# A change to a kernel

A Trainium2 kernel in raw Bass. Each change is traced through the code before it is run; then its result is given, and at the end why.

## The inputs

From the reference program:

~~~python
kernel_name = 'mk_seq_preln_d1_jaxref_r8_60f580'
_drawn_inputs = setup_inputs
def setup_inputs(seed: int=0):
    np.random.seed(seed)
    _w = jnp.asarray
    def _L0_attn_setup():
        import jax, jax.numpy as jnp
        import numpy as np
        DIM = 128
        H = 16
        HD = DIM // H
        BS = 64
        SPARSITY = 0.95
        SCALE = HD ** (-0.5)
        key = jax.random.key(seed)
        k1, k2, k3 = jax.random.split(key, 3)
        B, N = (2, 256)
        x = jax.random.normal(k1, (B, N, DIM), jnp.float32)
        qkv_w = jax.random.normal(k2, (3 * DIM, DIM), jnp.float32) * DIM ** (-0.5)
        proj_w = jax.random.normal(k3, (DIM, DIM), jnp.float32) * DIM ** (-0.5)
        proj_b = jnp.zeros((DIM,), jnp.float32)
        return {'x': x, 'qkv_w': qkv_w, 'proj_w': proj_w, 'proj_b': proj_b}
    _L0_attn_in = _L0_attn_setup()
    def _L0_ffn_setup():
        import jax, jax.numpy as jnp
        import numpy as np
        B, S, D, H, E, K = (4, 256, 128, 512, 4, 2)
        key = jax.random.key(seed)
        ks = jax.random.split(key, 7)
        s1 = 1.0 / np.sqrt(D)
        s2 = 1.0 / np.sqrt(H)
        return {'x': jax.random.normal(ks[0], (B, S, D), jnp.float32), 'w1': jax.random.uniform(ks[1], (E, D, H), jnp.float32, -s1, s1), 'b1': jax.random.uniform(ks[2], (E, H), jnp.float32, -s1, s1), 'w2': jax.random.uniform(ks[3], (E, H, D), jnp.float32, -s2, s2), 'b2': jax.random.uniform(ks[4], (E, D), jnp.float32, -s2, s2), 'wr': jax.random.uniform(ks[5], (D, E), jnp.float32, -s1, s1), 'br': jax.random.uniform(ks[6], (E,), jnp.float32, -s1, s1)}
    _L0_ffn_in = _L0_ffn_setup()
    _d = {'L0_attn_x': _L0_attn_in['x'], 'L0_attn_qkv_w': _L0_attn_in['qkv_w'], 'L0_attn_proj_w': _L0_attn_in['proj_w'], 'L0_attn_proj_b': _L0_attn_in['proj_b'], 'L0_ffn_w1': _L0_ffn_in['w1'], 'L0_ffn_b1': _L0_ffn_in['b1'], 'L0_ffn_w2': _L0_ffn_in['w2'], 'L0_ffn_b2': _L0_ffn_in['b2'], 'L0_ffn_wr': _L0_ffn_in['wr'], 'L0_ffn_br': _L0_ffn_in['br']}
    _x0 = _d['L0_attn_x']
    _d['L0_attn_x'] = jax.random.normal(jax.random.fold_in(jax.random.key(seed), 1), (16, 512, 128), dtype=_x0.dtype)
    del _x0
    return _d
def setup_inputs(seed=0):
    import zlib
    import numpy as np
    out = dict(_drawn_inputs(seed))
    spreads = {'L0_attn_proj_b': (0.0, 0.1)}
    factors = {}
    for name, (base, spread) in spreads.items():
        noise = np.random.default_rng([zlib.crc32(name.encode()), seed]).standard_normal(out[name].shape)
        drawn = base * np.exp(spread * noise) if base else spread * noise
        out[name] = jnp.asarray(drawn.astype(out[name].dtype))
    for name, factor in factors.items():
        out[name] = (out[name] * factor).astype(out[name].dtype)
    return out
~~~

## The kernel

This version passes the check below. Parts that the changes do not touch are left out, as marked.

~~~python
from contextlib import ExitStack
import numpy as np
import concourse.bass as bass
from concourse import mybir
F32 = mybir.dt.float32
F32R = mybir.dt.float32r
BF16 = mybir.dt.bfloat16
U32 = mybir.dt.uint32
U16 = mybir.dt.uint16
ALU = mybir.AluOpType
ACT = mybir.ActivationFunctionType
AXX = mybir.AxisListType.X
# ... lines 13 to 16 left out
BS = 64
M = N // BS
# ... lines 19 to 27 left out
KEYS = 2 * BS
PLANES = 3
KP = HQ * HD * PLANES
LOW, HIGH, VALUE = range(3)
# ... lines 32 to 39 left out
        self.full, self.free, self.at = full, free, {}
    def next(self, *use):
        self.at[use] = len(self.at) + 1
# ... lines 43 to 49 left out
def layer(nc, x, wqkv_t, wproj_t, proj_b, w1, b1_t, w2, b2, wr, br, ident, head_sum,
          head_one, block_rank, row_mine, row_base, expert_before, expert_rows, own_block, head_mask,
          query_rows, key_rows, out):
    with ExitStack() as ctx:
# ... lines 54 to 57 left out
        def sem(name):
            return ctx.enter_context(nc.semaphore(name))
# ... lines 60 to 90 left out
        qhi, qlo = qpair[:, 0, :], qpair[:, 1, :]
        qdiag = [sb(f"qdiag{i}", [KP, QUADS, HQ, N // 2], F32R) for i in range(2)]
        stage = sb("stage", [P, M, 3, BS], F32R)
        keys = [sb(f"keys{i}", [KP, M, QUADS, KEYS], F32R) for i in range(2)]
        vals = [sb(f"vals{i}", [P, M, KEYS]) for i in range(2)]
        qsum = sb("qsum", [P, M])
        ksum = sb("ksum", [P, M])
# ... lines 98 to 105 left out
        index = [sb(f"index{i}", [P, 1], U32) for i in range(2)]
# ... lines 107 to 118 left out
        mv2 = sb("mv2", [P, T, 2])
        veps2 = sb("veps2", [P, T])
        rstd2 = sb("rstd2", [P, T])
# ... lines 122 to 126 left out
        level, before = sb("level", [P, T, E, E]), sb("before", [P, T, E, E])
        earlier = sb("earlier", [P, T, E, E])
# ... lines 129 to 151 left out
        qtab = [nc.dram_tensor(f"q_table{i}", [P * PLANES, N], F32, kind="Internal").ap() for i in range(2)]
        constant = nc.dram_tensor("constant", [E, D], F32, kind="Internal").ap()
        s_ps = [ps(f"s_ps{i}", [P, 2 * N]) for i in range(2)]
        o_ps = ps("o_ps", [P, HQ, P])
# ... lines 156 to 166 stand in the diff
        bank_a, bank_v, bank_y = (Bank(sem(f"{n}_full"), sem(f"{n}_free")) for n in "avy")
        banks = {"a": (bank_a, a_ps), "v": (bank_v, v_ps), "y": (bank_y, y_ps)}
        dve_set, bias_hidden, bias_mask, experts_added, w1_copied, w1_split = (
            sem(n) for n in ("dve_set", "bias_hidden", "bias_mask", "experts_added", "w1_copied", "w1_split"))
        constant_out = sem("constant_out")
        mean_done, rstd_done, xpb_done, xn_done, xnhi_done = (
            sem(n) for n in ("mean_done", "rstd_done", "xpb_done", "xn_done", "xnhi_done"))
        veps_done, qk_done, index_done = (sem(n) for n in ("veps_done", "qk_done", "index_done"))
        q_zeroed = [sem(f"q_zeroed{g}") for g in range(2)]
        q_placed = [sem(f"q_placed{g}") for g in range(2)]
        scored, blockmaxed, shifted, exped, weighted_done = (
            sem(n) for n in ("scored", "blockmaxed", "shifted", "exped", "weighted_done"))
        o_copied, o_turned, att_done, k_high = sem("o_copied"), sem("o_turned"), sem("att_done"), sem("k_high")
        mean2_done, rstd2_done, xn2_done, split_hi, split_lo = (
            sem(n) for n in ("mean2_done", "rstd2_done", "xn2_done", "split_hi", "split_lo"))
        logits_less, gexp_done, up_full, gelued = (
            sem(n) for n in ("logits_less", "gexp_done", "up_full", "gelued"))
        gate_done, gates_out, summed = sem("gate_done"), sem("gates_out"), sem("summed")
        gate_in = [sem(f"gate_in{i}") for i in range(NG)]
        dve_step, tie_most, tie_turned = sem("dve_step"), sem("tie_most"), sem("tie_turned")
# ... lines 187 to 193 left out
        def times(b, ring):
            return b // ring + 1
        first = [(idn, ident), (wqkv, wqkv_t), (projb, proj_b)]
        second = [(hsum, head_sum), (rank, block_rank), (mine_of, row_mine), (rbase, row_base), (wproj, wproj_t),
                  (hone[0:HH].bitcast(U16), head_one), (hone[P // 2:P // 2 + HH].bitcast(U16), head_one)]
        heavy = [(w1_landing, w1.rearrange("e d h -> d e h")), (w2s, w2.rearrange("e (c p) d -> p (e c) d", p=P))]
        third = [(b1s, b1_t), (b2s, b2),
                 (earlier, expert_before), (erows, expert_rows),
# ... lines 202 to 208 stand in the diff
            return dram[:, :].rearrange("(n q) (d t s) -> t (q d) n s", q=HQ, d=HD, s=BS)[plane]
        def channels_of(dram):
            return dram[:, :].rearrange("(n h) (d c) -> (h d) n c", n=M, d=HD)
        def values_of(dram):
            return dram[:, :].rearrange("(n h) (d t s) -> t (h d) n s", n=M, d=HD, s=BS)[VALUE]
        def heads_of(ap):
            return ap.rearrange("p (h o) -> p h o", o=1)
        def block_ap(ap):
            return ap.rearrange("p (m s) -> p m s", s=BS)
        def bank_of(*use):
            return next(of for of, _ in banks.values() if use in of.at)
        def home_of(*use):
            return next(place for place in banks.values() if use in place[0].at)
        def pair_at(u):
            return divmod(u // 2, T)
        def tensor(pe):
# ... lines 225 to 238 left out
            def project(b, part, bank="a"):
                of, dst = banks[bank]
                was, part_of = of.next(part, b), slice("qkv".index(part) * D, ("qkv".index(part) + 1) * D)
                if bank != "a":
                    pe.wait_ge(bank_a.free, bank_a.at["xnT", b])
                if was:
                    pe.wait_ge(of.free, was)
                exact(dst[:], wqkvhi[:, part_of], wqkvlo[:, part_of], xnhi[:], xnlo[:]).then_inc(of.full, 1)
# ... lines 247 to 252 left out
            def scores(b, m):
# ... lines 254 to 256 left out
                if m == 0:
                    pe.wait_ge(own_k_in[j], STACKED * times(b, 2))
                if m % HALF == 0:
                    pe.wait_ge(sel_k_in[j][m // HALF], STACKED * times(b, 2))
# ... lines 261 to 264 left out
                for g in range(QUADS):
                    queries = qdiag[m // HALF][:, g, :, m % HALF * BS:(m % HALF + 1) * BS]
                    ins = pe.matmul(s_ps[i][:, g * HQ * BS:(g + 1) * HQ * BS].rearrange("p (h s) -> p h s", s=BS), keys[j][:, m, g, :],
# ... lines 268 to 270 left out
            def values(b, m):
                of, dst = banks["y" if b < 2 else "v"]
                was = of.next("values", b, m)
# ... lines 274 to 280 stand in the diff
                was = bank_v.next("max", b, m)
                pe.wait_ge(blockmaxed, 2 * (b * M + m) + 2)
                pe.wait_ge(bank_v.free, was)
                for k in range(2):
                    ins = pe.transpose(v_ps[:, k * P // 2:(k + 1) * P // 2].bitcast(BF16), rmax[m % 2][:, k, :], idn16[:])
                ins.then_inc(bank_v.full, 1)
            def shift(b, m):
                i = m % 2
                pe.wait_ge(bank_v.free, bank_v.at["max", b, m])
                for h in range(HH):
                    for half in range(2):
                        r = slice(half * P // 2, (half + 1) * P // 2)
                        ins = pe.matmul(s_ps[i][:, half * N + h * BS:half * N + (h + 1) * BS], hone[r, h, :], nmax[i][r, :],
                                        start=False, stop=True, skip_group_check=True)
                ins.then_inc(shifted, 1)
            def weighted(b, m):
# ... lines 297 to 299 left out
                pe.wait_ge(of.free, of.at["values", b, m])
# ... lines 301 to 372 left out
            def c_gates(b):
# ... lines 374 to 376 left out
                pe.transpose(a_ps[0:E * T, 0:P], gate[:].rearrange("p e t -> p (e t)"), idn[:]).then_inc(bank_a.full, 1)
            def c_turn(b, bank="y"):
# ... lines 379 to 381 left out
                pe.wait_ge(summed, (E - 1) * (b + 1))
                for k in range(T):
                    ins = pe.transpose(dst[:, k * P:(k + 1) * P], yT[:, k * P:(k + 1) * P], idn[:])
# ... lines 385 to 391 stand in the diff
                    ins = pe.matmul(y_ps[0:E, 0:D], g1m[:, k // C, k % C, :], w2s[:, k, :], start=(k == 0), stop=(k == UPS - 1))
                ins.then_inc(bank_y.full, 1)
            def bias_sum():
                was = bank_y.next("bias_sum", 0)
                pe.wait_ge(bank_y.free, was)
                pe.wait_ge(dve_set, ONES4)
                pe.matmul(y_ps[0:E, 0:D], ones4[:], cexp, start=True, stop=True).then_inc(bank_y.full, 1)
            def bias_columns():
                pe.wait_ge(bank_y.free, bank_y.next("bias_columns", 0))
                pe.wait_ge(experts_added, 1)
                pe.transpose(y_ps[:, 0:E], mexp, idn[0:E, 0:E]).then_inc(bank_y.full, 1)
            def keep_busy(times):
                pe.wait_ge(sel_out[0], 16)
                pe.wait_ge(bank_y.free, len(bank_y.at))
                for _ in range(times):
                    pe.matmul(y_ps[:, 0:3 * D], wqkvhi[:, 0:D], wqkvhi[:], start=True, stop=True)
            def begin(b):
                scores(b, 0)
                if b >= 1:
                    values(b, 0)
            def early(b):
                for m in range(M):
# ... lines 414 to 417 left out
                    if m + 1 < M and u >= 1:
                        values(b, m + 1)
                    shift(b, m)
                    if u == 0:
                        values(b, m)
                        values(b, m + 1)
                    if u >= 4 and u % 2 == 0:
                        o_columns(*pair_at(u - 4), "y")
                    if u >= 5 and u % 2:
                        o_project(*pair_at(u - 5), "y")
                    if u >= 3 and u % 2:
# ... lines 429 to 437 stand in the diff
                    if b == 1 and m == 6:
                        c_route(0, range(T))
                weighted(b, M - 1)
            pe.wait_ge(weights_in, FIRST)
            a_columns(0)
            pe.wait_ge(dve_set, WQKV_LO)
            project(0, "k", "y")
            project(0, "v", "v")
            project(0, "q")
            pe.wait_ge(attention_in, SECOND)
            a_products(0)
            a_columns(1)
            project(1, "k", "y")
            project(1, "v", "v")
            project(1, "q")
            a_products(1)
            a_columns(2)
# ... lines 455 to 460 stand in the diff
            for k in range(UPS):
                c_up(0, k)
                if k == 0:
# ... lines 464 to 559 left out
            pe.transpose(a_ps[0:1, 0:P], tiemax[:], idn[:]).then_inc(tie_turned, 1)
        def vector(v):
            steps = 0
            def step(ins):
                nonlocal steps
                steps += 1
                ins.then_inc(dve_step, 1)
                return steps
            def mean(src, stat, into, done):
                for k in range(T):
                    ins = v.bn_stats(stat[:, k, :], src[:, k, :])
                v.wait_ge(dve_step, step(ins))
# ... lines 572 to 574 left out
            def rows(src, m_v, rs, dst, done):
                for k in range(T):
                    ins = v.tensor_scalar(dst[:, k, :], src[:, k, :], m_v[:, k, 0:1], rs[:, k:k + 1], ALU.subtract, ALU.mult)
                ins.then_inc(done, 1)
            def a_stats(b):
                v.wait_ge(x_in[b % NX], 16 * times(b, NX))
# ... lines 581 to 586 left out
            def a_columns(b):
                v.wait_ge(xnhi_done, b + 1)
                v.tensor_tensor(xnlo[:], a_ps[:], xnhi[:].bitcast(F32), ALU.subtract).then_inc(bank_a.free, 1)
            def a_q_sum(b):
                v.wait_ge(bank_a.full, bank_a.at["q", b])
                return step(v.tensor_reduce(qsum[:], block_ap(a_ps[:]), AXX, ALU.add))
            def a_q_parts(b):
                if b >= 1:
# ... lines 595 to 600 stand in the diff
                total = step(v.tensor_reduce(ksum[:], kview, AXX, ALU.add))
                v.tensor_tensor(stage[:, :, 0, :], kview, stage[:, :, 1, :].bitcast(F32), ALU.subtract).then_inc(bank_a.free, 1)
                return total
            def a_k(b, bank="a"):
                of, src = banks[bank]
                kview = block_ap(src[:])
# ... lines 607 to 609 left out
                v.tensor_copy(stage[:, :, 1, :], kview).then_inc(k_high, 1)
                total = step(v.tensor_reduce(ksum[:], kview, AXX, ALU.add))
                v.wait_ge(k_high, b + 1)
                v.tensor_tensor(stage[:, :, 0, :], kview, stage[:, :, 1, :].bitcast(F32), ALU.subtract).then_inc(of.free, 1)
                return total
            def a_qk(total):
                v.wait_ge(dve_step, total)
                v.tensor_tensor(qk[:], heads_of(qsum[:]).broadcast_to([P, M, M]),
                                ksum[:].rearrange("p (o n) -> p o n", o=1).broadcast_to([P, M, M]),
                                ALU.mult).then_inc(qk_done, 1)
            def a_select(b):
# ... lines 621 to 625 left out
                v.wait_ge(dve_step, step(v.tensor_reduce(cown[:], crow[:].rearrange("p m n -> p n m"), AXX, ALU.add)))
                v.wait_ge(dve_step, step(v.tensor_reduce(ctop[:], cown[:], AXX, ALU.max)))
                v.wait_ge(dve_step, step(v.tensor_tensor(cties[:], cown[:], ctop[:].broadcast_to([P, M]), ALU.is_ge)))
                tied = step(v.tensor_reduce(ties[:, b:b + 1], cties[:], AXX, ALU.add))
                v.wait_ge(dve_step, step(v.tensor_tensor(crank[:], cties[:], rank[:], ALU.mult)))
                v.wait_ge(dve_step, step(v.tensor_reduce(cbest[:], crank[:], AXX, ALU.max)))
                if b >= 2:
                    v.wait_ge(gathered, 16 * (b - 1))
                v.tensor_scalar(index[j][:], cbest[:], -float(H), rbase[:], ALU.mult, ALU.add).then_inc(index_done, 1)
                return tied
            def block_max(b, m):
                u = b * M + m
                for half in range(2):
                    v.wait_ge(scored, 2 * u + 1 + half)
                    if half == 0 and u >= 2:
                        v.wait_ge(bank_v.full, bank_v.at["max", (u - 2) // M, (u - 2) % M])
# ... lines 642 to 644 left out
            def row_max(b, m):
                u = b * M + m
                v.wait_ge(bank_v.full, bank_v.at["max", b, m])
                if u >= 2:
                    v.wait_ge(shifted, u - 1)
                v.tensor_reduce(nmax[m % 2][:].rearrange("h (b c) -> h b c", b=2),
                                v_ps[:, 0:P].bitcast(BF16).rearrange("h (b g c) -> h b c g", b=2, g=4), AXX, ALU.max,
                                negate=True).then_inc(bank_v.free, 1)
            def o_rows(b, pair):
                n, src = b * T + pair, o_ps[:].rearrange("p a c -> p (a c)")
                if n < EARLY:
                    of, src = home_of("rows", b, pair)
# ... lines 657 to 660 left out
                v.wait_ge(dve_step, step(v.reciprocal(heads_of(rden[:]), heads[:, :, HD:HD + 1])))
                if n >= 1:
                    was = ("att", (n - 1) // T, (n - 1) % T)
                    v.wait_ge(bank_of(*was).full, bank_of(*was).at[was])
                v.tensor_tensor(att[:], heads[:, :, 0:HD], heads_of(rden[:]).broadcast_to([P, H, HD]),
                                ALU.mult).then_inc(of.free if n < EARLY else att_done, 1)
            def o_project(b, pair):
                of, src = home_of("proj", b, pair)
                v.wait_ge(of.full, of.at["proj", b, pair])
                if pair == 0:
                    v.wait_ge(xpb_done, b + 1)
                    if b >= N2:
                        v.wait_ge(out_done[b % N2], 16 * times(b - N2, N2))
# ... lines 674 to 679 left out
            def c_rows(b):
                v.wait_ge(rstd2_done, b + 1)
# ... lines 682 to 693 left out
            def c_logits(b):
# ... lines 695 to 701 left out
                v.tensor_tensor(gexp[:], logit[:], lmax[:].rearrange("p (t o) -> p t o", o=1).broadcast_to([P, T, E]),
                                ALU.subtract).then_inc(logits_less, 1)
# ... lines 704 to 706 left out
                v.wait_ge(dve_step, step(v.tensor_tensor(before[:], before[:], level[:], ALU.max)))
                return step(v.tensor_reduce(beats[:], before[:], AXX, ALU.add))
            def c_gates(b, ranked):
                v.wait_ge(dve_step, ranked)
                v.wait_ge(gexp_done, b + 1)
                v.wait_ge(dve_step, step(v.scalar_tensor_tensor(gexp[:], beats[:], 2.0, gexp[:], ALU.is_lt, ALU.mult)))
                v.wait_ge(dve_step, step(v.tensor_reduce(gsum[:], gexp[:], AXX, ALU.add)))
                v.wait_ge(dve_step, step(v.reciprocal(gsum[:], gsum[:])))
# ... lines 715 to 718 left out
            def c_gates_turned(b):
# ... lines 720 to 722 left out
                v.tensor_copy(gateT[:], a_ps[0:E * T, 0:P]).then_inc(bank_a.free, 1)
            def c_gated(b, e):
                of, i = bank_of("down", b, e), (E * b + e) % NG
                src = next(s for bank, s in banks.values() if bank is of)
                v.wait_ge(of.full, of.at["down", b, e])
                v.wait_ge(gate_in[i], 16 * times(E * b + e, NG))
                if b == 0 and e == 0:
                    v.wait_ge(bank_y.free, bank_y.at["bias_columns", 0])
                if b >= 1 and e == 0:
                    last = bank_of("turned", b - 1)
                    v.wait_ge(last.full, last.at["turned", b - 1])
                dst = yT if e == 0 else gate_cols[i]
                v.scalar_tensor_tensor(dst[:], src[:], mT[:, e:e + 1], gate_cols[i][:], ALU.add, ALU.mult).then_inc(of.free, 1)
            def c_add(b):
                of, i = bank_of("turned", b), b % N2
                src = next(s for bank, s in banks.values() if bank is of)
                v.wait_ge(of.full, of.at["turned", b])
                rows = x2[i][:].rearrange("p t d -> p (t d)")
                v.tensor_tensor(rows, src[:], rows, ALU.add).then_inc(of.free, 1)
            def bias_masked():
                v.wait_ge(bias_hidden, 1)
                v.wait_ge(experts_in, THIRD)
                v.tensor_tensor(g1m[:], erows[:], g1[:].rearrange("p e (c o) -> p e c o", o=1).broadcast_to([P, E, C, E]),
                                ALU.mult).then_inc(bias_mask, 1)
            def bias_out():
                v.wait_ge(bank_y.full, bank_y.at["bias_out", 0])
                v.tensor_tensor(cexp, y_ps[0:E, 0:D], b2s, ALU.add).then_inc(bank_y.free, 1)
            def bias_sum():
                v.wait_ge(bank_y.full, bank_y.at["bias_sum", 0])
                v.tensor_tensor(mexp, y_ps[0:E, 0:D], cexp, ALU.subtract).then_inc(bank_y.free, 1)
                v.wait_ge(bank_y.free, bank_y.at["bias_sum", 0])
# ... lines 754 to 765 left out
            v.wait_ge(weights_in, FIRST)
            v.tensor_copy(wqkvhi[:], wqkv[:]).then_inc(dve_set, 1)
            v.wait_ge(dve_set, WQKV_HI)
            v.tensor_tensor(wqkvlo[:], wqkv[:], wqkvhi[:].bitcast(F32), ALU.subtract).then_inc(dve_set, 1)
# ... lines 770 to 775 left out
            a_q_parts(0)
            v.wait_ge(attention_in, SECOND)
# ... lines 778 to 783 left out
            total = max(total, a_q_sum(1))
            a_qk(total)
            a_q_parts(1)
# ... lines 787 to 789 left out
            bias_masked()
            block_max(0, 0)
            for b in range(2):
# ... lines 793 to 811 stand in the diff
                    if b == 1 and m == 4:
                        c_rows(0)
                    if b == 1 and m == 6:
# ... lines 815 to 830 left out
            for b in range(2, B):
                ahead = b + 1 < B
                for m in range(M):
# ... lines 834 to 846 left out
                    if ahead and m == 2:
                        q_total = a_q_sum(b + 1)
                        a_q_parts(b + 1)
                    if ahead and m == 3:
                        k_total = a_k_low(b + 1)
# ... lines 852 to 888 left out
            v.tensor_reduce(tiemax[:], ties[:], AXX, ALU.max).then_inc(tie_most, 1)
            v.wait_ge(tie_turned, 1)
            v.wait_ge(dve_step, step(v.tensor_reduce(tieall[:], a_ps[0:1, 0:P], AXX, ALU.max)))
            v.tensor_scalar(tieflag[:], tieall[:], 1.5, None, ALU.is_gt)
        def scalar(act):
            def a_columns(b):
# ... lines 895 to 897 left out
                act.copy(xnhi[:], a_ps[:]).then_inc(xnhi_done, 1)
            def a_v(b, bank="a"):
                of, src = banks[bank]
# ... lines 901 to 908 stand in the diff
                act.copy(stage[:, :, 1, :], block_ap(a_ps[:])).then_inc(k_high, 1)
            def values(b, m):
                u = b * M + m
                of, src = home_of("values", b, m)
                act.wait_ge(of.full, of.at["values", b, m])
                if u >= 3:
                    act.wait_ge(weighted_done, u - 2)
                act.copy(vaug[u % 3][:, :, 0:HD], src[:, 0:P].rearrange("p (h d) -> p h d", d=HD)).then_inc(of.free, 1)
# ... lines 917 to 923 left out
            def o_copy(b, pair):
                n = b * T + pair
                act.wait_ge(weighted_done, 2 * n + 2)
                if 1 <= n <= EARLY:
                    was = ("rows", (n - 1) // T, (n - 1) % T)
                    act.wait_ge(bank_of(*was).full, bank_of(*was).at[was])
                elif n >= 1:
                    act.wait_ge(o_turned, n - EARLY)
                act.copy(oT[:].rearrange("p a c -> p (a c)"), o_ps[:].rearrange("p a c -> p (a c)")).then_inc(o_copied, 1)
            def o_columns(b, pair):
                n = b * T + pair
                of, src = home_of("att", b, pair)
                act.wait_ge(of.full, of.at["att", b, pair])
                if n >= 1:
                    was = ("proj", (n - 1) // T, (n - 1) % T)
                    act.wait_ge(bank_of(*was).full, bank_of(*was).at[was])
                act.copy(attT[:], src[:, 0:P]).then_inc(of.free, 1)
            def c_columns(b):
# ... lines 942 to 946 left out
                act.copy(xn2T[:], a_ps[:]).then_inc(bank_a.free, 1)
# ... lines 948 to 965 left out
            act.wait_ge(experts_in, THIRD)
# ... lines 967 to 969 left out
            for b in range(2):
                for m in range(M):
                    u = b * M + m
                    if m + 1 < M and u >= 1:
                        values(b, m + 1)
                    shift_exp(b, m)
                    if u == 0:
                        values(b, m)
                        values(b, m + 1)
                    if m in (2, 4, 6):
# ... lines 980 to 989 stand in the diff
                if b == 0:
                    values(1, 0)
            o_columns(1, T - 2)
            c_logits(0)
            for k in range(UPS):
# ... lines 995 to 997 left out
                if k == 8:
                    act.wait_ge(bank_y.full, bank_y.at["bias_columns", 0])
                    act.copy(mT[:], y_ps[:, 0:E]).then_inc(bank_y.free, 1)
                if k == UP_SPREAD:
                    values(2, 0)
# ... lines 1003 to 1032 left out
        def pool(g):
            inverses = 0
            def inverse(b, m_v, ve, rs, mean_of, done):
                nonlocal inverses
                inverses += 1
                g.wait_ge(mean_of, b + 1)
                g.tensor_scalar(ve[:], m_v[:, :, 1], EPS, None, ALU.add).then_inc(veps_done, 1)
                g.wait_ge(veps_done, inverses)
                g.tensor_tensor(rs[:], ve[:], neg_half[:], ALU.pow).then_inc(done, 1)
# ... lines 1042 to 1046 left out
            def a_select(b):
# ... lines 1048 to 1053 left out
                g.indirect_dma_start(
                    out=selected[:], out_offset=None, in_=table[b][:, :],
                    in_offset=bass.IndirectOffsetOnAxis(ap=index[j][:, 0:1], axis=0)).then_inc(gathered, 16)
            def c_split(b):
                g.wait_ge(split_hi, b + 1)
# ... lines 1059 to 1065 stand in the diff
            def c_sum(b, e):
                of = bank_of("down", b, e)
                g.wait_ge(of.free, of.at["down", b, e])
                if e >= 2:
# ... lines 1070 to 1076 left out
            inverse(0, mv, veps, rstd, mean_done, rstd_done)
            inverse(1, mv, veps, rstd, mean_done, rstd_done)
            zero_q(1)
            g.wait_ge(weights_in, FIRST)
            a_rows(0)
            a_select(0)
            a_rows(1)
            inverse(2, mv, veps, rstd, mean_done, rstd_done)
# ... lines 1085 to 1092 stand in the diff
            split_w1(3)
            inverse(3, mv, veps, rstd, mean_done, rstd_done)
            inverse(1, mv2, veps2, rstd2, mean2_done, rstd2_done)
            for b in range(2, B):
                for m in range(M):
                    if b + 1 < B:
                        if m == 1:
                            a_rows(b + 1)
                        if m == stages[3] + 1:
# ... lines 1102 to 1107 left out
                if b + 2 < B:
                    inverse(b + 2, mv, veps, rstd, mean_done, rstd_done)
                inverse(b, mv2, veps2, rstd2, mean2_done, rstd2_done)
# ... lines 1111 to 1116 left out
        def sync(s):
            def load_x(b):
                i = b % NX
                if b >= NX:
                    of = bank_of("proj", b - NX, T - 1)
                    s.wait_ge(of.free, of.at["proj", b - NX, T - 1])
                s.dma_start(xs[i][:], x[b].rearrange("(t p) d -> p t d", p=P)).then_inc(x_in[i], 16)
# ... lines 1124 to 1137 stand in the diff
                    s.wait_ge(scored, 2 * M * (b - 1))
                for t in range(PLANES):
                    s.dma_start(keys[b % 2][t::PLANES, :, :, 0:BS].bitcast(F32).rearrange("p m g k -> p (m g) k"),
                                key_rows_of(table[b], STACK[t])).then_inc(own_k_in[b % 2], 16)
            def put_q(b):
# ... lines 1143 to 1147 left out
                s.dma_start(into[:, 0, :], qhi.bitcast(F32)).then_inc(q_out, 16)
                s.dma_start(into[:, 1:3, :], qpair[:].bitcast(F32)).then_inc(q_out, 16)
            def place_q(b, half):
                s.wait_ge(q_out, 2 * 16 * (b + 1))
# ... lines 1152 to 1172 left out
            def take_values(b):
                for half in range(2):
                    s.wait_ge(sel_out[half], 16 * (b + 1))
                if b >= 2:
                    of = bank_of("values", b - 2, M - 1)
                    s.wait_ge(of.full, of.at["values", b - 2, M - 1])
                s.dma_start(vals[b % 2][:, :, BS:], values_of(chosen[b])).then_inc(sel_v_in[b % 2], 16)
# ... lines 1180 to 1190 left out
            def take_gate(b, e):
                n = E * b + e
                s.wait_ge(gates_out, 16 * (b + 1))
                if n >= NG:
                    b_was, e_was = divmod(n - NG, E)
                    if e_was == 0:
                        of = bank_of("down", b_was, e_was)
# ... lines 1198 to 1202 left out
            load_x(0)
            load(first, weights_in)
            load_x(1)
# ... lines 1206 to 1212 stand in the diff
            load(third, experts_in)
# ... lines 1214 to 1220 stand in the diff
            take_own(1)
            put_selected(1)
# ... lines 1223 to 1234 stand in the diff
            s.wait_ge(experts_added, 1)
            s.dma_start(constant, mexp).then_inc(constant_out, 16)
            for b in range(1, B):
                if b >= 2 and b + 2 < B:
                    load_x(b + 2)
                if b >= 3:
                    store(b - 3)
# ... lines 1242 to 1248 stand in the diff
                    place_q(b + 1, 1)
                if b >= 1:
                    put_gates(b - 1)
# ... lines 1252 to 1260 left out
            for b in range(B - N2, B):
                s.wait_ge(out_done[b % N2], 16 * times(b, N2))
# ... lines 1263 to 1269 left out
        turn, g_x, g_out = sem("turn"), sem("g_x"), sem("g_out")
# ... lines 1271 to 1297 left out
        def general_tensor(pe):
# ... lines 1299 to 1306 left out
            for n, name in enumerate("qk"):
                part = slice(n * D, (n + 1) * D)
                pe.wait_ge(turn, begins[name,])
                exact(a_ps[:], wqkvhi[:, part], wqkvlo[:, part], xnhi[:], xnlo[:]).then_inc(turn, 1)
# ... lines 1311 to 1316 left out
            pe.matmul(a_ps[:, 0:M * M], hsum[:], qk[:].rearrange("p m n -> p (m n)"), start=True, stop=True).then_inc(turn, 1)
            pe.wait_ge(turn, begins["bias columns",])
            pe.transpose(a_ps[0:M * M, 0:P], ceq[:].rearrange("p m n -> p (m n)"), idn[:]).then_inc(turn, 1)
            for h in range(H):
                for k in range(T):
# ... lines 1322 to 1329 left out
                    pe.wait_ge(turn, begins["values", h, k])
# ... lines 1331 to 1334 left out
            for k in range(T):
                pe.wait_ge(turn, begins["att", k])
                pe.transpose(v_ps[:, 0:P], gatt[:, k, :], idn[:]).then_inc(turn, 1)
                pe.wait_ge(turn, begins["project", k])
# ... lines 1339 to 1359 left out
        def general_vector(v):
# ... lines 1361 to 1378 left out
            v.tensor_tensor(xnlo[:], a_ps[:], xnhi[:].bitcast(F32), ALU.subtract).then_inc(turn, 1)
            for name, total in (("q sum", qsum), ("k sum", ksum)):
                v.wait_ge(turn, begins[name,])
                v.tensor_reduce(total[:], block_ap(a_ps[:]), AXX, ALU.add).then_inc(turn, 1)
            v.wait_ge(turn, begins["qk",])
            v.tensor_tensor(qk[:], heads_of(qsum[:]).broadcast_to([P, M, M]),
                            ksum[:].rearrange("p (o n) -> p o n", o=1).broadcast_to([P, M, M]), ALU.mult).then_inc(turn, 1)
# ... lines 1386 to 1389 left out
            v.tensor_reduce(cmax[:], crow[:], AXX, ALU.max).then_inc(turn, 1)
# ... lines 1391 to 1397 left out
            v.tensor_copy(gbias, a_ps[0:M * M, 0:P]).then_inc(turn, 1)
            for h in range(H):
# ... lines 1400 to 1403 left out
                for k in range(T):
                    v.wait_ge(turn, begins["max", h, k])
                    v.tensor_reduce(gmax[:], s_ps[0][:, 0:N], AXX, ALU.max, negate=True).then_inc(turn, 1)
                    v.wait_ge(turn, begins["scale", h, k])
                    v.tensor_scalar(gmax[:], gmax[:], SCALE, None, ALU.mult).then_inc(turn, 1)
                    v.wait_ge(turn, begins["inverse", h, k])
# ... lines 1410 to 1423 left out
            v.tensor_reduce(lmax[:], logit[:], AXX, ALU.max).then_inc(turn, 1)
# ... lines 1425 to 1431 left out
            v.tensor_tensor(gexp[:], logit[:], lmax[:].rearrange("p (t o) -> p t o", o=1).broadcast_to([P, T, E]),
                            ALU.subtract).then_inc(turn, 1)
# ... lines 1434 to 1438 left out
            v.tensor_reduce(beats[:], before[:], AXX, ALU.add).then_inc(turn, 1)
# ... lines 1440 to 1442 left out
            v.tensor_reduce(gsum[:], gexp[:], AXX, ALU.add).then_inc(turn, 1)
# ... lines 1444 to 1448 left out
            for e in range(E):
                v.wait_ge(turn, begins["constant", e])
                for k in range(T):
                    ins = v.scalar_tensor_tensor(x2[0][:, k, :], gm[:, e * D:(e + 1) * D], gate[:, e, k:k + 1], x2[0][:, k, :],
                                                 ALU.mult, ALU.add)
                ins.then_inc(turn, 1)
            for e in range(E):
                v.wait_ge(turn, begins["add", e])
                for k in range(T):
                    ins = v.scalar_tensor_tensor(x2[0][:, k, :], y_ps[:, k * P:(k + 1) * P], gate[:, e, k:k + 1], x2[0][:, k, :],
# ... lines 1459 to 1485 left out
        def general_pool(g):
            def inverse(names, m_v, ve, rs):
                g.wait_ge(turn, begins[names[0],])
                g.tensor_scalar(ve[:], m_v[:, :, 1], EPS, None, ALU.add).then_inc(turn, 1)
                g.wait_ge(turn, begins[names[1],])
                g.tensor_tensor(rs[:], ve[:], neg_half[:], ALU.pow).then_inc(turn, 1)
# ... lines 1492 to 1561 left out
~~~

## The check

Each version is built for the chip and then run in the instruction-level simulator with its race detector on. The run must end, and the outputs must be finite and agree with the reference within bounds. A version can fail by a data race, a semaphore race, a deadlock, NaN or inf, wrong values, a read of memory that it has not written, or a refusal by the build. The simulator fills memory that was never written with NaN and refuses most reads of bytes that still belong to an earlier tile.

## Change 1, to the kernel above

~~~diff
--- before.py
+++ after.py
@@ -156,11 +156,13 @@
         v_ps = ps("v_ps", [P, N])
         a_ps = ps("a_ps", [P, N])
         y_ps = ps("y_ps", [P, N])
-        weights_in, attention_in, experts_in, heavy_in = (
-            sem(n) for n in ("weights_in", "attention_in", "experts_in", "heavy_in"))
+        weights_in, attention_in, experts_in, heavy_in, w2_in = (
+            sem(n) for n in ("weights_in", "attention_in", "experts_in", "heavy_in", "w2_in"))
         x_in = [sem(f"x_in{i}") for i in range(NX)]
         table_out, q_out = sem("table_out"), sem("q_out")
-        own_k_in, own_v_in, sel_v_in = ([sem(f"{n}{i}") for i in range(2)] for n in ("own_k_in", "own_v_in", "sel_v_in"))
+        q_high, q_summed, own_valued = sem("q_high"), sem("q_summed"), sem("own_valued")
+        own_k_in, sel_v_in = ([sem(f"{n}{i}") for i in range(2)] for n in ("own_k_in", "sel_v_in"))
+        v_staged = sem("v_staged")
         sel_k_in = [[sem(f"sel_k_in{i}{half}") for half in range(2)] for i in range(2)]
         gathered, sel_out = sem("gathered"), [sem(f"sel_out{half}") for half in range(2)]
         out_done = [sem(f"out_done{i}") for i in range(N2)]
@@ -202,7 +204,7 @@
                  (wrs, wr), (brs, br), (own, own_block),
                  (hmask, head_mask)]
         PLACED = HQ * 16
-        FIRST, SECOND, THIRD, HEAVY = 16 * len(first), 16 * len(second), 16 * len(third), 16 * len(heavy)
+        FIRST, SECOND, THIRD = 16 * len(first), 16 * len(second), 16 * len(third)
         STACKED = 16 * PLANES
         stages = (2, 3, 4, 5)
         def key_rows_of(dram, plane):
@@ -274,7 +276,11 @@
                 if was:
                     pe.wait_ge(of.free, was)
                 if m == 0:
-                    pe.wait_ge(own_v_in[b % 2], 16 * times(b, 2))
+                    own_of = bank_of("v", b)
+                    if b == 2:
+                        pe.wait_ge(own_valued, 1)
+                    else:
+                        pe.wait_ge(own_of.free, own_of.at["v", b])
                     pe.wait_ge(sel_v_in[b % 2], 16 * times(b, 2))
                 pe.transpose(dst[:, 0:P], vals[b % 2][:, m, :], idn[:]).then_inc(of.full, 1)
             def row_max(b, m):
@@ -385,7 +391,7 @@
                 ins.then_inc(of.full, 1)
             def bias_out():
                 was = bank_y.next("bias_out", 0)
-                pe.wait_ge(heavy_in, HEAVY)
+                pe.wait_ge(w2_in, 16)
                 pe.wait_ge(bank_y.free, was)
                 pe.wait_ge(bias_mask, 1)
                 for k in range(UPS):
@@ -429,9 +435,9 @@
                         o_rows(*pair_at(u - 3), "v")
                     if m >= 1:
                         weighted(b, m - 1)
-                    if b == 0 and m in stages[:3]:
-                        project(2, "qkv"[stages.index(m)])
-                    if b == 0 and m == stages[3]:
+                    if b == 0 and m in (2, 4):
+                        project(2, "k" if m == 2 else "v")
+                    if b == 0 and m == 6:
                         a_products(2)
                     if b == 1 and m == 5:
                         c_columns(0)
@@ -455,6 +461,7 @@
             keep_busy(10)
             begin(0)
             pe.wait_ge(dve_set, IDN16)
+            project(2, "q")
             early(0)
             begin(1)
             early(1)
@@ -595,6 +602,17 @@
                     v.wait_ge(q_out, 2 * 16 * b)
                 v.wait_ge(dve_step, step(v.tensor_copy(qhi, a_ps[:])))
                 v.tensor_tensor(qlo, a_ps[:], qhi.bitcast(F32), ALU.subtract).then_inc(bank_a.free, 1)
+            def a_q_early(b):
+                v.wait_ge(bank_a.full, bank_a.at["q", b])
+                v.tensor_reduce(qsum[:], block_ap(a_ps[:]), AXX, ALU.add).then_inc(q_summed, 1)
+            def a_q_low(b):
+                v.wait_ge(q_high, 1)
+                v.tensor_tensor(qlo, a_ps[:], qhi.bitcast(F32), ALU.subtract).then_inc(bank_a.free, 1)
+            def a_k_sum(b):
+                v.wait_ge(k_high, b + 1)
+                return step(v.tensor_reduce(ksum[:], block_ap(a_ps[:]), AXX, ALU.add))
+            def a_k_rest(b):
+                v.tensor_tensor(stage[:, :, 0, :], block_ap(a_ps[:]), stage[:, :, 1, :].bitcast(F32), ALU.subtract).then_inc(bank_a.free, 1)
             def a_k_low(b):
                 kview = block_ap(a_ps[:])
                 v.wait_ge(k_high, b + 1)
@@ -793,19 +811,23 @@
                 for m in range(M):
                     u = b * M + m
                     row_max(b, m)
+                    if u == 0:
+                        a_q_early(2)
+                    if u == 2:
+                        a_q_low(2)
+                    if u == 3:
+                        k_total = a_k_sum(2)
+                    if u == 4:
+                        a_k_rest(2)
+                        v.wait_ge(q_summed, 1)
+                        a_qk(k_total)
                     if m + 1 < M:
                         block_max(b, m + 1)
                     if u >= 5 and u % 2:
                         o_project(*pair_at(u - 5))
                     if u >= 3 and u % 2:
                         o_rows(*pair_at(u - 3))
-                    if b == 0 and m == 2:
-                        q_total = a_q_sum(2)
-                        a_q_parts(2)
-                    if b == 0 and m == 3:
-                        k_total = a_k_low(2)
-                        a_qk(max(q_total, k_total))
-                    if b == 0 and m == 5:
+                    if b == 0 and m == 6:
                         tied = a_select(2)
                     if b == 1 and m == 3:
                         c_stats(0)
@@ -901,8 +923,25 @@
                 act.wait_ge(of.full, of.at["v", b])
                 if b >= 1:
                     act.wait_ge(table_out, 16 * b)
-                    act.wait_ge(own_v_in[(b - 1) % 2], 16 * times(b - 1, 2))
-                act.copy(stage[:, :, 2, :].bitcast(F32), block_ap(src[:])).then_inc(of.free, 1)
+                if b == 2:
+                    act.copy(stage[:, :, VALUE, :].bitcast(F32), block_ap(src[:])).then_inc(of.free, 1)
+                    return
+                act.copy(stage[:, :, VALUE, :].bitcast(F32), block_ap(src[:])).then_inc(v_staged, 1)
+                if b > 2:
+                    last = bank_of("values", b - 2, M - 1)
+                    act.wait_ge(last.full, last.at["values", b - 2, M - 1])
+                act.copy(vals[b % 2][:, :, 0:BS], block_ap(src[:])).then_inc(of.free, 1)
+            def own_values(b):
+                of = bank_of("v", b)
+                act.wait_ge(of.free, of.at["v", b])
+                last = bank_of("values", b - 2, M - 1)
+                act.wait_ge(last.full, last.at["values", b - 2, M - 1])
+                act.copy(vals[b % 2][:, :, 0:BS], stage[:, :, VALUE, :].bitcast(F32)).then_inc(own_valued, 1)
+            def a_q_high(b):
+                act.wait_ge(bank_a.full, bank_a.at["q", b])
+                act.wait_ge(q_summed, 1)
+                act.wait_ge(q_out, 2 * 16 * b)
+                act.copy(qhi, a_ps[:]).then_inc(q_high, 1)
             def a_k_high(b):
                 act.wait_ge(bank_a.full, bank_a.at["k", b])
                 act.wait_ge(table_out, 16 * b)
@@ -980,10 +1019,14 @@
                         o_copy(b, (m - 2) // 2)
                     if u >= 4 and u % 2 == 0:
                         o_columns(*pair_at(u - 4))
-                    if b == 0 and m == stages[1]:
+                    if b == 0 and m == 1:
+                        a_q_high(2)
+                    if b == 0 and m == 2:
                         a_k_high(2)
-                    if b == 0 and m == stages[2]:
+                    if b == 0 and m == 4:
                         a_v(2)
+                    if b == 1 and m == 0:
+                        own_values(2)
                     if b == 1 and m == 5:
                         c_columns(0)
                 o_copy(b, T - 1)
@@ -1059,7 +1102,7 @@
                 g.tensor_tensor(xn2lo[:], xn2T[:], xn2hi[:].bitcast(F32), ALU.subtract).then_inc(split_lo, 1)
             def split_w1(e):
                 if e == 0:
-                    g.wait_ge(heavy_in, HEAVY)
+                    g.wait_ge(heavy_in, 16)
                 g.tensor_copy(w1hi[:, e, :], w1_landing[:, e, :]).then_inc(w1_copied, 1)
                 g.wait_ge(w1_copied, e + 1)
                 g.tensor_tensor(w1lo[:, e, :], w1_landing[:, e, :], w1hi[:, e, :].bitcast(F32), ALU.subtract).then_inc(w1_split, 1)
@@ -1085,8 +1128,8 @@
             a_select(1)
             a_rows(2)
             a_select(2)
+            inverse(0, mv2, veps2, rstd2, mean2_done, rstd2_done)
             split_w1(0)
-            inverse(0, mv2, veps2, rstd2, mean2_done, rstd2_done)
             split_w1(1)
             split_w1(2)
             c_split(0)
@@ -1124,14 +1167,14 @@
             def load(arrays, arrived):
                 for dst, src in arrays:
                     s.dma_start(dst if isinstance(dst, bass.AP) else dst[:], src).then_inc(arrived, 16)
-            def put_table(b, of_k, of_v):
+            def put_table(b, of_k):
                 s.wait_ge(of_k.free, of_k.at["k", b])
-                s.wait_ge(of_v.free, of_v.at["v", b])
+                if b == 2:
+                    of_v = bank_of("v", b)
+                    s.wait_ge(of_v.free, of_v.at["v", b])
+                else:
+                    s.wait_ge(v_staged, b + 1 if b < 2 else b)
                 s.dma_start(channels_of(table[b]), stage[:].bitcast(F32).rearrange("p n t s -> p n (t s)")).then_inc(table_out, 16)
-                if b >= 2:
-                    of = bank_of("values", b - 2, M - 1)
-                    s.wait_ge(of.full, of.at["values", b - 2, M - 1])
-                s.dma_start(vals[b % 2][:, :, 0:BS], stage[:, :, VALUE, :].bitcast(F32)).then_inc(own_v_in[b % 2], 16)
             def take_own(b):
                 s.wait_ge(table_out, 16 * (b + 1))
                 if b >= 2:
@@ -1206,7 +1249,7 @@
             s.wait_ge(dve_set, HONE_ZERO)
             load(second, attention_in)
             load_x(2)
-            put_table(0, bank_y, bank_v)
+            put_table(0, bank_y)
             put_q(0)
             take_own(0)
             place_q(0, 0)
@@ -1214,7 +1257,7 @@
             put_selected(0)
             take_keys(0, 0)
             take_values(0)
-            put_table(1, bank_y, bank_v)
+            put_table(1, bank_y)
             take_keys(0, 1)
             place_q(0, 1)
             put_q(1)
@@ -1223,12 +1266,13 @@
             take_selected(1)
             put_q(2)
             place_q(1, 0)
-            put_table(2, bank_a, bank_a)
+            put_table(2, bank_a)
             place_q(1, 1)
-            load(heavy, heavy_in)
+            load(heavy[:1], heavy_in)
             take_own(2)
             put_selected(2)
             take_selected(2)
+            load(heavy[1:], w2_in)
             place_q(2, 0)
             load_x(3)
             place_q(2, 1)
@@ -1242,7 +1286,7 @@
                 if b >= 2 and b + 1 < B:
                     put_q(b + 1)
                     place_q(b + 1, 0)
-                    put_table(b + 1, bank_a, bank_a)
+                    put_table(b + 1, bank_a)
                     take_own(b + 1)
                     put_selected(b + 1)
                     take_selected(b + 1)
~~~

### Trace

1. Hunks in order.
- Semaphores: adds `w2_in`, `q_high`, `q_summed`, `own_valued`, `v_staged`; drops the pair `own_v_in`. Drops the constant `HEAVY`.
- PE `values`: at m=0 the own-value wait becomes `own_valued` (b=2) or bank free of ("v", b).
- PE `bias_out`: waits `w2_in` 16.
- PE `early(0)`: k of batch 2 at m=2, v at m=4, products at m=6; q now sits before `early(0)`.
- DVE: new `a_q_early`, `a_q_low`, `a_k_sum`, `a_k_rest`, at u=0, 2, 3, 4; `a_select(2)` at m=6.
- ACT: `a_v` writes `stage` and `vals`; new `own_values`, `a_q_high`; new places in the loop.
- Pool: `split_w1` waits 16; `inverse(0, mv2…)` goes before `split_w1(0)`.
- SP: `put_table` loses its value DMA and a wait; w1 and w2 load separately.

2. Bank `a` for batch 2: are uses and frees still in one order? PE order is xnT, q, k, v, products. `project` takes `was` from `of.next` and waits `of.free`. Frees come from DVE `a_columns`, then `a_q_low` (qlo), `a_k_rest`, then ACT `a_v(2)`. That matches q, k, v one for one. `project(2, "q")` reads xnhi and xnlo, and the xnlo write is what increments the free count it waits for. The DVE `a_columns(2)` call is in lines left out, before the loop or not is unseen; the printed loop body holds none.

3. q of batch 2, three engines on `a_ps`. DVE `a_q_early` waits `bank_a.full`, reduces, and increments `q_summed`. ACT `a_q_high` waits full, then `q_summed` 1, then `q_out` 64, copies `qhi`, and increments `q_high`. DVE `a_q_low` waits `q_high` 1. ACT and DVE therefore never read the bank together, which the Trainium skill counts as a PSUM collision even for two reads. Could `qlo` overwrite bytes still leaving by `put_q(1)`? `put_q` adds 32 per batch, so 64 means batches 0 and 1 have left, and `q_high` carries that to DVE. The write is ordered.

4. Can the `q_out` 64 wait stall ACT for ever at u=1? SP reaches `put_q(1)` after `take_keys(0, 0)`, `take_values(0)`, `put_table(1)`, `take_keys(0, 1)`, `place_q(0, 1)`. `put_table(1)` needs k free on bank y and `v_staged` 2, both from work issued before the loops. `take_values(0)` needs the gather for batch 0, done by Pool before the loops. Nothing on that list needs ACT past u=1 in the printed lines.

5. Trips by hand.
- u=0: PE has issued q before `early(0)`; DVE does `row_max(0,0)`, `a_q_early`.
- u=1: ACT does `shift_exp(0,1)` (PE `shift(0,1)` precedes), `a_q_high`.
- u=2: DVE does `row_max(0,2)`, then `a_q_low`; PE issues that transpose before `project(2,"k")`, which waits for the free. ACT does `o_copy(0,0)`, needing `weighted_done` 2; PE `weighted(0,1)` precedes the project. Then `a_k_high(2)` with `table_out` 32.
- u=3: DVE `a_k_sum` waits `k_high` 3, the third increment, from ACT at m=2. `o_rows` comes later on DVE, and PE needs its result only at u=4.
- u=4: DVE does `row_max(0,4)`, `a_k_rest`, `a_qk`; PE's transpose precedes `project(2,"v")`. ACT `a_v(2)` ends its m=4 trip.
- u=6: PE `a_products(2)` after weighted(0,5); DVE `block_max(0,7)` needs scores issued before it, then `a_select(2)`.
No cycle shows.

6. `a_qk` operands: `k_total` comes from `a_k_sum`'s `step`, and `dve_step` is waited for. qsum is covered by `q_summed` 1. Does writing `qk` overtake PE's read of batch 1? DVE reads products 1 through bank full in `a_select(1)`; its call is left out, but it must precede for the index of batch 1 that the loop needs.

7. `stage` VALUE. Batches 0, 1: ACT writes it, increments `v_staged` to 1, 2; `put_table` waits `b + 1`. Batch 2: `a_v(2)` returns without `v_staged`, and `put_table(2)` waits `of_v.free`. Batch 3: `a_v(3)` makes it 3 and `put_table(3)` waits `b`, 3. Each later one agrees. Overwrite: `a_v(b)` waits `table_out` 16·b, so the previous table DMA has read it. The dropped `own_v_in` wait guarded only the removed DMA. `own_values(2)` also reads it and increments `own_valued`; PE `values(2, 0)` waits for that before it issues `project(3, "v")`, whose full count `a_v(3)` waits for.

8. `vals[:, :, 0:BS]`. b=0 and b=1 are first writes. b=3 waits values (1, 7) full, so slot 1 has been read; a middle batch likewise. b=2: why not in `a_v(2)`? At b=0, m=4 slot 0 is still read by `values(0, 5..7)`. `own_values(2)` at b=1, m=0 waits ("values", 0, 7) full, issued by PE at m=6 of batch 0. It also waits ("v", 2) free, so its source has landed. PE `values(2, 0)` waits `own_valued` 1. For other b, PE waits the free increment attached to the `vals` copy, the second of the two copies. Shapes are [P, M, BS] on both sides; PSUM to SBUF is legal on ACT and the bytes equal those the DMA moved.

9. Does the removed SP wait on values (0, 7) guard something else? `take_values(2)` keeps its own wait; `take_own` keeps `scored`. The w1 load after `place_q(1, 1)` may now be issued sooner; where `w1_landing` lives is in lines left out, so no finding rests there.

10. w1 and w2. `split_w1(0)` waits 16, met by the only transfer on `heavy_in`; `heavy[:1]` is w1. `bias_out` reads `w2s` after `w2_in` 16. Do the down products read `w2s` before it? Their lines are left out; DVE `c_gated` for (0, 0) waits for `bias_columns`, which follows `bias_out`, and that suggests the PE order. Other uses of `HEAVY` would be unseen. The w2 load follows `take_selected(2)`, whose needs do not include w2.

11. Pool: `inverse(0, mv2…)` waits `mean2_done` 1 from DVE `c_stats(0)` at b=1, m=3. That stage needs no w1 split; `a_select(2)` precedes it, so the gather is not delayed. `veps_done` follows the trace count `inverses`, which follows the call order. `split_w1(0)` feeds the later `c_up`.

12. Later DVE `a_q_parts(3)` writes `qhi` after ACT's write: DVE passed `q_high`, and `q_out` 96 covers the DMA. Ordered.

13. Weighing: no printed line yields a fault. The riskiest new access is ACT's write of `vals[0]` in `own_values(2)`, closed by `act.wait_ge(last.full, last.at["values", b - 2, M - 1])`. Next is `w2s` without the heavy wait in the unseen down products. The forecast is a pass.

Verdict before the run: it passes the check (chance of passing: 83 in 100).

### Result

The version passed the check. It also gave the right result on a Trainium2 chip.

## Why change 1 passed

A near version failed with a data race:

~~~text
PsumBankConflict: PSUM bank conflict (core 0): DVE READ(a_ps) and the earlier Activation READ(a_ps) both use PSUM bank 6, partitions 0-31, and nothing orders them: the earlier instruction is Activation instruction #19 and engine DVE is only synchronized with Activation instructions through #15.
Prior Instruction I-12427 : ACT TensorCopy wait:S[table_out]>=32 out=[dt.float32r@stage_set+64:[[1536, 128], [192, 8], [1, 64]]] in=[dt.float32@a_ps_set:[[512, 128], [1, 512]]]  update:S[k_high]++1
[cut]
~~~

From that version to this one (the hunks that bear on the fault; 5 others are left out):

~~~diff
--- before.py
+++ after.py
@@ -161,5 +161,5 @@
         x_in = [sem(f"x_in{i}") for i in range(NX)]
         table_out, q_out = sem("table_out"), sem("q_out")
-        q_high = sem("q_high")
+        q_high, q_summed, own_valued = sem("q_high"), sem("q_summed"), sem("own_valued")
         own_k_in, sel_v_in = ([sem(f"{n}{i}") for i in range(2)] for n in ("own_k_in", "sel_v_in"))
         v_staged = sem("v_staged")
@@ -600,12 +603,14 @@
                 v.wait_ge(dve_step, step(v.tensor_copy(qhi, a_ps[:])))
                 v.tensor_tensor(qlo, a_ps[:], qhi.bitcast(F32), ALU.subtract).then_inc(bank_a.free, 1)
+            def a_q_early(b):
+                v.wait_ge(bank_a.full, bank_a.at["q", b])
+                v.tensor_reduce(qsum[:], block_ap(a_ps[:]), AXX, ALU.add).then_inc(q_summed, 1)
             def a_q_low(b):
                 v.wait_ge(q_high, 1)
                 v.tensor_tensor(qlo, a_ps[:], qhi.bitcast(F32), ALU.subtract).then_inc(bank_a.free, 1)
             def a_k_sum(b):
-                v.wait_ge(bank_a.full, bank_a.at["k", b])
+                v.wait_ge(k_high, b + 1)
                 return step(v.tensor_reduce(ksum[:], block_ap(a_ps[:]), AXX, ALU.add))
             def a_k_rest(b):
-                v.wait_ge(k_high, b + 1)
                 v.tensor_tensor(stage[:, :, 0, :], block_ap(a_ps[:]), stage[:, :, 1, :].bitcast(F32), ALU.subtract).then_inc(bank_a.free, 1)
             def a_k_low(b):
@@ -918,11 +924,21 @@
                 if b >= 1:
                     act.wait_ge(table_out, 16 * b)
+                if b == 2:
+                    act.copy(stage[:, :, VALUE, :].bitcast(F32), block_ap(src[:])).then_inc(of.free, 1)
+                    return
                 act.copy(stage[:, :, VALUE, :].bitcast(F32), block_ap(src[:])).then_inc(v_staged, 1)
-                if b >= 2:
+                if b > 2:
                     last = bank_of("values", b - 2, M - 1)
                     act.wait_ge(last.full, last.at["values", b - 2, M - 1])
                 act.copy(vals[b % 2][:, :, 0:BS], block_ap(src[:])).then_inc(of.free, 1)
+            def own_values(b):
+                of = bank_of("v", b)
+                act.wait_ge(of.free, of.at["v", b])
+                last = bank_of("values", b - 2, M - 1)
+                act.wait_ge(last.full, last.at["values", b - 2, M - 1])
+                act.copy(vals[b % 2][:, :, 0:BS], stage[:, :, VALUE, :].bitcast(F32)).then_inc(own_valued, 1)
             def a_q_high(b):
                 act.wait_ge(bank_a.full, bank_a.at["q", b])
+                act.wait_ge(q_summed, 1)
                 act.wait_ge(q_out, 2 * 16 * b)
                 act.copy(qhi, a_ps[:]).then_inc(q_high, 1)
~~~

The easiest break was bank `a` during batch 2, where ACT and DVE both read `a_ps` directly, for k as before and now for q too. The skill page on PSUM says two engines on one bank and quadrant collide, two reads included.

For k, `a_k_sum` waits `k_high` at `b + 1`, which is 3 for batch 2; that increment sits on ACT's `act.copy(stage[:, :, 1, :], block_ap(a_ps[:]))`, so DVE reads only after ACT has finished. In the near version `a_k_sum` waited `bank_a.full` instead, and `k_high` came only in `a_k_rest`. Its message shows exactly this: a DVE READ of `a_ps` in bank 6 unordered with an ACT READ whose instruction I-12427 updates `k_high`. The message as shown does not print the DVE instruction; of DVE's two reads of k in the near version, only the `ksum` reduce did not wait for `k_high`.

For q, `act.wait_ge(q_summed, 1)` in `a_q_high` puts ACT behind DVE's `qsum` reduce, and `q_high` puts `a_q_low` behind ACT. The near `a_q_high` lacked that wait; whether something else ordered the two q reads there rests on lines not shown, and the message names only the k read.

The same diff also moves the batch 2 value copy into `own_values(2)`, ordered by the values full wait and `own_valued`. The shown message does not bear on it.

The trace in hindsight. The forecast was right. Step 3 decided the q half: `q_summed`, then `q_high`, keep ACT and DVE apart on `a_ps`. The k half, where the near version failed, is covered only in step 5 by "`a_k_sum` waits `k_high` 3, the third increment", without naming the collision it prevents. Step 13 ranked `own_values(2)` as riskiest, while the shown near run failed on bank `a`. Recounted: `q_out` 64, `k_high` 3, `v_staged` 3 for batch 3, `own_valued` 1 all agree. Steps 2, 6, 9 and 10 leaned on left-out lines (`a_columns(2)`, the `a_select(1)` call, `w1_landing`, the down products); the pass settles these for the simulator, and the given chip result was right as well.

To carry over. When a change splits the readers of one PSUM tile between ACT and DVE, check each pair of reads for a wait on the other engine's completed instruction, direct or through another engine; both waiting on the bank's full count does not by itself order the two reads.
